# A change to a kernel

A Trainium2 kernel in raw Bass. Each change is traced through the code before it is run; then its result is given, and at the end why.

## The inputs

The reference program's inputs, by name, type and shape:

~~~text
L0_attn_x: float32 [4, 1024, 256]
L0_attn_w_q: float32 [256, 256]
L0_attn_w_k: float32 [256, 64]
L0_attn_w_v: float32 [256, 64]
L0_attn_w_o: float32 [256, 256]
L0_attn_attn_norm_w: float32 [256]
L0_attn_moe_norm_w: float32 [256]
L0_attn_gate_w: float32 [256, 8]
L0_attn_w1: float32 [8, 256, 128]
L0_attn_w3: float32 [8, 256, 128]
L0_attn_w2: float32 [8, 128, 256]
L0_ffn_gate_w: float32 [704, 256]
L0_ffn_up_w: float32 [704, 256]
L0_ffn_down_w: float32 [256, 704]
L0_ffn_gate_s: float32 [704]
L0_ffn_up_s: float32 [704]
L0_ffn_down_s: float32 [256]
~~~

## The kernel

This version passes the check below. Parts that the changes do not touch are left out, as marked.

~~~python
from contextlib import ExitStack
import numpy as np
import concourse.bass as bass
from concourse import mybir
P = 128
F32 = mybir.dt.float32
F32R = mybir.dt.float32r
BF16 = mybir.dt.bfloat16
ALU = mybir.AluOpType
ACT = mybir.ActivationFunctionType
AX_X = mybir.AxisListType.X
B, L, D = 4, 1024, 256
NH, NKV, HD = 16, 4, 16
NE, INTER = 8, 128
FI = 704
EPS = 1e-5
SCALE = HD ** -0.5
ROPE_BASE = 10000.0
TILES = L // P
CH = 512
CHUNKS = L // CH
CT = CH // P
KD = D // P
FM = -(-FI // P)
FIP = FM * P
GH = NH // NKV
QK = (NH + NKV) * HD
QKV = QK + NKV * HD
NEG = -1e30
# ... lines 30 to 33 left out
VW = 32
# ... lines 35 to 42 left out
def attention_plan():
# ... lines 44 to 46 left out
    for g in range(NKV):
        for c in range(CHUNKS):
            steps = (c + 1) * CT
            ahead = [("max", g + 1, c, u) for u in range(len(smax_units(c)))] if g + 1 < NKV else []
            for kt in range(steps):
# ... lines 52 to 65 left out
                lo, hi = len(ahead) * kt // steps, len(ahead) * (kt + 1) // steps
# ... lines 67 to 70 left out
NORM_JOBS = 4
# ... lines 72 to 86 left out
EARLY_FROM, EARLY = 6, 6
def early_steps(plan, j):
    lead = [s for s in plan if s[0] != "score"][:next(n for n, s in enumerate(plan) if s[0] == "score")]
    part = lead[EARLY * (j - EARLY_FROM):EARLY * (j - EARLY_FROM + 1)] if j >= EARLY_FROM else []
# ... lines 91 to 104 left out
class Count:
    def __init__(self, sem, per, base=0):
        self.sem, self.per, self.base = sem, per, base
    def at(self, b, k):
        return b * self.per + (k + self.base)
def build(nc, x, w_q, w_k, w_v, w_o, attn_w, moe_w, gate_w, w1, w3, w2,
# ... lines 111 to 128 left out
    with ctx:
        def sb(name, shape, dt):
            return ctx.enter_context(nc.sbuf_tensor(name, shape, dt))
        def sem(name):
            return ctx.enter_context(nc.semaphore(name))
        def count(name, per, base=0):
            return Count(sem(name), per, base)
        def pair(name, shape):
            return [sb(name + "_hi", shape, F32R), sb(name + "_lo", shape, F32R)]
        wqkv = pair("wqkv", [P, KD, QKV])
        wo = pair("wo", [P, KD, D])
        wg1 = pair("wg1", [P, KD, NE, INTER])
        wu3 = pair("wu3", [P, KD, NE, INTER])
        wd2 = pair("wd2", [P, NE, D])
        wgate = pair("wgate", [P, KD, P])
        fgate = pair("fgate", [P, KD, FIP])
        fup = pair("fup", [P, KD, FIP])
        fdown = pair("fdown", [P, FM, D])
        scale_g = sb("scale_g", [P, FM], F32)
        scale_u = sb("scale_u", [P, FM], F32)
        norm_a = sb("norm_a", [P, KD], F32)
        norm_m = sb("norm_m", [P, KD], F32)
        ident = sb("ident", [P, P], F32)
        identb = sb("identb", [P, P], BF16)
        causal = sb("causal", [P, P], BF16)
        pick = sb("pick", [P, NE, P], BF16)
        cos_t = sb("cos_t", [P, TILES, HD], F32)
        sin_t = sb("sin_t", [P, TILES, HD], F32)
        ramp = sb("ramp", [P, CT, NE], F32)
        half_neg = sb("half_neg", [P, 8], F32)
        xr = sb("xr", [P, 4, D], F32)
        st6 = sb("st6", [P, 4, 6], F32)
        mv = sb("mv", [P, TILES, 2], F32)
        rstd = sb("rstd", [P, TILES], F32)
        nmr = sb("nmr", [P, TILES], F32)
# ... lines 164 to 166 left out
        gsil = sb("gsil", [P, TILES, D], F32)
        vt = sb("vt", [P, TILES, NKV, VW], F32)
# ... lines 169 to 177 left out
        rt = sb("rt", [P, 8, CT, NE], F32)
        rs = sb("rs", [P, 10, CT], F32)
        cpart = sb("cpart", [P, CT, 3, NE], BF16)
        cT = sb("cT", [P, CHUNKS, CH], BF16)
        def shared(*stages):
            made, sizes = [], []
            for stage in stages:
                with ExitStack() as here:
                    got, size = [], 0
                    for name, shape, dt in stage:
                        got.append(here.enter_context(nc.sbuf_tensor(name, shape, dt)))
                        size += int(np.prod(shape[1:])) * (2 if dt == BF16 else 4)
                made.append(got)
                sizes.append(size)
            ctx.enter_context(nc.sbuf_tensor("hold_" + stages[0][0][0], [P, max(sizes)], mybir.dt.uint8))
            return made
        ((stage_w,), (qs, ks), (aoT_hi, aoT_lo, x1, hm, lgT, sgm, gu_hi, gu_lo)) = shared(
            [("stage_w", [P, 4, 2048], F32)],
            [("qs", [P, NH, L], BF16), ("ks", [P, NKV, L], BF16)],
            [("aoT_hi", [P, KD, CH], F32R), ("aoT_lo", [P, KD, CH], F32R), ("x1", [P, TILES, D], F32),
             ("hm", [P, CT, D], F32), ("lgT", [NE, CHUNKS, CH], F32), ("sgm", [P, 2, CH], F32),
             ("gu_hi", [P, 3, CH], F32R), ("gu_lo", [P, 3, CH], F32R)])
        ((pexp,), (xn, sgf, hd_hi, hd_lo)) = shared(
            [("pexp", [P, 4, 2, CH], F32)],
            [("xn", [P, CT, D], F32), ("sgf", [P, 2, CH], F32),
# ... lines 203 to 206 left out
        ((ao, ot), (qk, ra, rb, parts)) = shared(
            [("ao", [P, TILES, D], F32), ("ot", [P, 2, CH], F32)],
            [("qk", [P, 2, QK], F32), ("ra", [P, 2, QK], F32), ("rb", [P, 2, QK], F32),
             ("parts", [P, 2, 3, QK], BF16)])
        aoT, gu, hd, hmT = [aoT_hi, aoT_lo], [gu_hi, gu_lo], [hd_hi, hd_lo], [hmT_hi, hmT_lo]
        ps_spare = ctx.enter_context(nc.psum_tensor("ps_spare", [P, 2, 512], F32))
        ps_main = ctx.enter_context(nc.psum_tensor("ps_main", [P, 4, 512], F32))
        ps_acc = ctx.enter_context(nc.psum_tensor("ps_acc", [P, 2, 512], F32))
        w_in = [sem(f"w_in{i}") for i in range(4)]
        norm_in = sem("norm_in")
        small_in = sem("small_in")
        w_scaled = sem("w_scaled")
        w_hi_done = sem("w_hi_done")
        w_lo_done = sem("w_lo_done")
        consts = sem("consts")
        pchain0 = sem("pchain0")
        x_in = [count(f"x_in{i}", 16 * 3 * TILES // 4, 16 * TILES // 4) for i in range(4)]
        x_used = count("x_used", 2 * TILES, TILES)
        st_done = count("st_done", CHUNKS, CHUNKS)
        rstd_done = count("rstd_done", CHUNKS, CHUNKS)
        ratt_done = count("ratt_done", CHUNKS, CHUNKS)
        xt_ps = count("xt_ps", NORM_JOBS, NORM_JOBS)
        xhi_done = count("xhi_done", NORM_JOBS, NORM_JOBS)
        xlo_done = count("xlo_done", NORM_JOBS, NORM_JOBS)
        qkv_ps = count("qkv_ps", TILES)
# ... lines 232 to 238 left out
        fg_ps = count("fg_ps", CHUNKS * FM)
        fu_ps = count("fu_ps", CHUNKS * FM)
        fsil_done = count("fsil_done", CHUNKS * FM)
        fh_done = count("fh_done", CHUNKS * FM)
        fhi_done = count("fhi_done", CHUNKS * FM)
        flo_done = count("flo_done", CHUNKS * FM)
        fd_ps = count("fd_ps", CHUNKS * FM)
# ... lines 246 to 276 left out
        N_EX = CHUNKS * NE
# ... lines 278 to 287 left out
        fin_done = count("fin_done", 2 * CHUNKS, 1)
        out_sem = count("out_sem", 16 * 2 * CHUNKS, 1)
# ... lines 290 to 293 left out
        x_v = x.rearrange("b (t p) d -> b p t d", p=P)
        out_v = out.rearrange("b (t p) d -> b p t d", p=P)
        staged = [
            ("wqkv", wqkv, KD * QKV, "norm_a"),
            ("fgate", fgate, KD * FIP, None),
            ("fup", fup, KD * FIP, None),
            ("fdown", fdown, FM * D, "down"),
            ("wo", wo, KD * D, None),
            ("wgate", wgate, KD * P, "norm_m"),
            ("wg1", wg1, KD * NE * INTER, "norm_m"),
            ("wu3", wu3, KD * NE * INTER, "norm_m"),
            ("wd2", wd2, NE * D, None),
        ]
        LOADS = {"wqkv": 3, "fgate": 1, "fup": 1, "fdown": 3, "wo": 1, "wgate": 1,
                 "wg1": KD, "wu3": KD, "wd2": 1}
        SLOT_OF = {name: n % 4 for n, (name, *_) in enumerate(staged)}
        ds_b = ao[:, 0, :]
        def landed(name):
            n = [s[0] for s in staged].index(name)
            return 16 * sum(LOADS[staged[m][0]] for m in range(n % 4, n + 1, 4))
        def flat(t):
            return t[:, :, :].rearrange("p a b -> p (a b)") if len(t.shape) == 3 else \
                t[:, :, :, :].rearrange("p a b c -> p (a b c)")
        def turned(half, src):
            views = []
            for k in range(KD):
# ... lines 320 to 330 stand in the diff
        def wait_apart(eng, sem, value):
            if not isinstance(value, int):
                value = eng.to_reg(value)
                eng.wait_ge(consts, 1)
            eng.wait_ge(sem, value)
# ... lines 336 to 363 stand in the diff
                    v = s.rearrange("p (k n) -> p k n", k=KD)
                    sp.dma_start(v[:, :, 0:NH * HD], w_q.rearrange("(k p) n -> p k n", p=P)).then_inc(i, 16)
# ... lines 366 to 377 stand in the diff
                    sp.dma_start(ds_b, fd_s.rearrange("(a n) -> a n", a=1).to_broadcast([P, D])).then_inc(i, 16)
# ... lines 379 to 385 stand in the diff
                    w = w1 if name == "wg1" else w3
                    v = s.rearrange("p (k e n) -> p k e n", k=KD, e=NE)
                    for k in range(KD):
                        sp.dma_start(v[:, k, :, :], w[:, k * P:(k + 1) * P, :].rearrange("e p n -> p e n")).then_inc(i, 16)
                else:
                    sp.dma_start(s.rearrange("p (e n) -> p e n", e=NE), w2.rearrange("e p n -> p e n")).then_inc(i, 16)
            def load_x(b, n, last):
                if n < 4:
                    wait_apart(sp, fin_done.sem, fin_done.at(b, 0))
                    wait_apart(sp, x_used.sem, x_used.at(b, 0))
                elif n < 2 * TILES + 4:
                    wait_apart(sp, x_used.sem, x_used.at(b, n - 3))
                else:
                    wait_apart(sp, fin_done.sem, fin_done.at(b, (n - 2 * TILES - 4) // 2 + 1))
                ahead = 1 if TILES <= n < 2 * TILES and not last else 0
                i = n % TILES
                sp.dma_start(xr[:, n % 4, :], x_v[b + ahead, :, i, :] if isinstance(b, int) else
                             x_v[bass.ds(b + ahead, 1), :, i, :].rearrange("a p d -> (a p) d"))\
                    .then_inc(x_in[n % 4].sem, 16)
            def body(b, last):
                for n in range(4):
                    load_x(b, n, last)
                sp.wait_ge(w_lo_done, len(staged))
                wait_apart(sp, fin_done.sem, fin_done.at(b, 0))
                wait_apart(sp, out_sem.sem, out_sem.at(b, 0))
                for c in range(CHUNKS):
                    wait_apart(sp, parts_out.sem, parts_out.at(b, (c + 1) * CT))
                    for a in range(2):
                        for t, (qp, kp) in enumerate(TERMS):
                            r, x = slice(t * HD, (t + 1) * HD), slice(c * CH, (c + 1) * CH)
                            row = kp % 2 * NKV * HD
                            if a == 0:
                                sp.dma_start(ks[r, :, x], qkT[row:row + NKV * HD, 6 + kp // 2, x])\
# ... lines 419 to 421 left out
                for s in plan:
                    if s[0] == "mrow":
                        _, g, c = s
# ... lines 425 to 429 left out
                for i in range(0, TILES, 2):
                    wait_apart(sp, fin_done.sem, fin_done.at(b, i // 2 + 1))
# ... lines 432 to 435 left out
                        out_v[bass.ds(b, 1), :, i:i + 2, :].rearrange("a p t d -> (a p) t d")
                    sp.dma_start(dst, x1[:, i:i + 2, :]).then_inc(out_sem.sem, 16)
            with sp.Fori(0, B - 1) as b:
                body(b, False)
            body(B - 1, True)
# ... lines 441 to 474 stand in the diff
                link(nc.gpsimd.tensor_scalar(ptmp[:, 0:CT], mv[:, t, 1], EPS, None, ALU.add))
                link(nc.gpsimd.tensor_tensor(rstd[:, t], ptmp[:, 0:CT], half_neg[:, 0:CT], ALU.pow))
                link(nc.gpsimd.tensor_tensor(nmr[:, t], mv[:, t, 0], rstd[:, t], ALU.mult))
                nc.gpsimd.tensor_scalar(nmr[:, t], nmr[:, t], -1.0, None, ALU.mult).then_inc(rstd_done.sem, 1)
                link(nc.gpsimd.tensor_tensor(ptmp[:, 4:8], rstd[:, t], rstd[:, t], ALU.mult))
                link(nc.gpsimd.tensor_tensor(ptmp[:, 4:8], ptmp[:, 4:8], mv[:, t, 1], ALU.mult))
                link(nc.gpsimd.tensor_scalar(ptmp[:, 4:8], ptmp[:, 4:8], EPS, None, ALU.add))
                nc.gpsimd.tensor_tensor(ratt[:, t], ptmp[:, 4:8], half_neg[:, 0:CT], ALU.pow)\
# ... lines 483 to 492 stand in the diff
                    k[0] += 1
                    ins.then_inc(pchain, 1)
                    wait_apart(pool, pchain, b * PCHAIN + k[0])
                def rope(i):
                    pool.wait_ge(qkv_out.sem, qkv_out.at(b, i + 1))
                    if i >= 2:
                        pool.wait_ge(parts_done.sem, parts_done.at(b, i - 1))
                    cos = cos_t[:, i, :].rearrange("p (a r h) -> p a r h", a=1, h=1)
                    for o, s in zip(blocks(ra[:, i % 2, :]), blocks(qk[:, i % 2, :])):
                        last = nc.gpsimd.tensor_tensor(o, s, cos.to_broadcast(list(o.shape)), ALU.mult)
                    last.then_inc(ra_done.sem, 1)
                def pool_side(steps):
                    for kind, *at in steps:
                        if kind == "hm":
                            c, = at
                            pool.wait_ge(st2_done.sem, st2_done.at(b, c + 1))
                            link(nc.gpsimd.tensor_tensor(ptmp2[:, c, :], mv2[:, c, :, 0], mv2[:, c, :, 0], ALU.mult))
# ... lines 510 to 513 left out
                        elif kind == "stats":
                            factors(b, at[0], link)
                def ones_below_k():
                    pool.wait_ge(w_lo_done, len(staged))
                    pool.wait_ge(fin_done.sem, fin_done.at(b, 0))
                    wait_apart(pool, out_sem.sem, out_sem.at(b, 0))
# ... lines 520 to 523 left out
                for j in range(CHUNKS * FM):
# ... lines 525 to 532 left out
                    nc.gpsimd.tensor_tensor(hd_lo[:, j % 2, :], sgf[:, j % 2, :], hd_hi[:, j % 2, :].bitcast(F32),
                                            ALU.subtract).then_inc(flo_done.sem, 1)
                d = 0
                for s in late:
                    pool_side([s])
                    if s[0] == "score" and s[3] >= s[2] * CT:
                        for pr in range(2):
# ... lines 540 to 542 left out
                            nc.gpsimd.affine_select(out=v, in_=v, compare_op=ALU.is_ge, fill=0.0, base=0,
                                                    pattern=[[0, 2], [1, P]], channel_multiplier=-1)\
                                .then_inc(tri_done.sem, 1)
                            d += 1
                for n in range(N_EX):
# ... lines 548 to 551 left out
                    nc.gpsimd.tensor_tensor(gu_lo[:, n % 3, :], sgm[:, n % 2, :], gu_hi[:, n % 3, :].bitcast(F32),
                                            ALU.subtract).then_inc(mlo_done.sem, 1)
# ... lines 554 to 556 left out
                body(b)
        @block.scalar
        def _(act):
            def take_norm(b, q, bank):
                c, k = divmod(q, KD)
# ... lines 562 to 582 stand in the diff
                    act.wait_ge(qkv_ps.sem, qkv_ps.at(b, i + 1))
                    if i >= 2:
                        act.wait_ge(ra_done.sem, ra_done.at(b, i - 1))
                        act.wait_ge(rb_done.sem, rb_done.at(b, i - 1))
                    if i == 0:
                        act.wait_ge(ratt_done.sem, ratt_done.at(b, 0))
                    nc.scalar.activation(qk[:, i % 2, :], ps_spare[:, 0, 0:QK], ACT.Copy, scale=ratt[:, i:i + 1])
                    nc.scalar.activation(vt[:, i, :, 0:HD],
                                         ps_spare[:, 0, QK:QKV].rearrange("p (h e) -> p h e", e=HD),
                                         ACT.Copy, scale=ratt[:, i:i + 1]).then_inc(qkv_out.sem, 1)
                def take_parts(i):
# ... lines 594 to 596 left out
                    nc.scalar.activation(qkT[:, 0:7, t], v[:, 0:7, :], ACT.Copy)
                    nc.scalar.activation(qkT[0:NKV * HD, 7, t], v[0:NKV * HD, 7, :], ACT.Copy)\
                        .then_inc(parts_out.sem, 1)
                def ffn_tail(c):
                    act.wait_ge(fd_ps.sem, fd_ps.at(b, (c + 1) * FM))
                    nc.scalar.activation(gsil[:, c * CT:(c + 1) * CT, :].rearrange("p t d -> p (t d)"),
# ... lines 603 to 606 left out
                for j in range(CHUNKS * FM):
                    c, m = divmod(j, FM)
# ... lines 609 to 615 left out
                    nc.scalar.activation(sgf[:, j % 2, :], ps_main[:, j % 2, :], ACT.Silu, scale=scale_g[:, m:m + 1])\
# ... lines 617 to 626 left out
                    nc.scalar.activation(hd_hi[:, j % 2, :], sgf[:, j % 2, :], ACT.Copy).then_inc(fhi_done.sem, 1)
                ffn_tail(CHUNKS - 1)
                def act_side(steps):
                    for kind, *at in steps:
# ... lines 631 to 637 left out
                        elif kind == "hmt":
                            c, k = at
                            act.wait_ge(hmt_ps.sem, hmt_ps.at(b, c * KD + k + 1))
                            nc.scalar.activation(hmT[0][:, k, c * CH:(c + 1) * CH], ps_spare[:, side_bank(c, k), :],
                                                 ACT.Copy).then_inc(hmhi_done.sem, 1)
                        elif kind == "lg":
                            c, = at
                            act.wait_ge(lg_ps.sem, lg_ps.at(b, c + 1))
                            nc.scalar.activation(lgT[:, c, :], ps_spare[0:NE, side_bank(c, 0), :], ACT.Copy)\
# ... lines 647 to 651 left out
                        elif kind == "ct_out":
                            c, = at
                            act.wait_ge(ct_ps.sem, ct_ps.at(b, c + 1))
                            nc.scalar.activation(cT[0:3 * NE, c, :],
                                                 ps_spare[0:3 * NE, side_bank(c, 0), :].bitcast(BF16)[:, 0:CH], ACT.Copy)\
                                .then_inc(ct_done.sem, 1)
                        elif kind == "xt":
                            take_norm(b, at[0], 1)
                for s in late:
                    act_side([s])
                    if s[0] == "score":
                        _, g, c, kt = s
                        q0 = max(0, kt - c * CT) * P
                        w = CH - q0
                        for pr in range(2):
# ... lines 667 to 670 left out
                            nc.scalar.activation(pexp[:, n % 4, :, 0:w], ps_main[:, 2 * pr:2 * pr + 2, 0:w], ACT.Exp,
                                                 scale=SCALE).then_inc(exp_done.sem, 1)
                    if s[0] == "value" and s[3] == (s[2] + 1) * CT - 1:
                        _, g, c, kt = s
# ... lines 675 to 678 left out
                        nc.scalar.activation(ot[:, h % 2, :], ps_acc[:, h % 2, :], ACT.Copy).then_inc(ot_done.sem, 1)
                for n in range(N_EX):
# ... lines 681 to 687 left out
                    if n >= 3:
                        act.wait_ge(md_ps.sem, md_ps.at(b, n - 2))
                    nc.scalar.activation(gu_hi[:, n % 3, :], sgm[:, n % 2, :], ACT.Copy).then_inc(mhi_done.sem, 1)
                    act_side(BESIDE_EXPERTS.get((n, "b"), []))
            with act.Fori(0, B) as b:
# ... lines 693 to 713 stand in the diff
                t = slice(c * CH, (c + 1) * CH)
                dve.wait_ge(xhi_done.sem, xhi_done.at(b, q + 1))
                nc.vector.tensor_tensor(xnT[1][:, k, t], ps_spare[:, bank, :], xnT[0][:, k, t].bitcast(F32),
                                        ALU.subtract).then_inc(xlo_done.sem, 1)
            linked = [0]
            def link(ins, wait):
# ... lines 720 to 757 stand in the diff
                    k[0] += 1
                    ins.then_inc(dchain, 1)
                    if wait:
                        wait(dve, dchain, b * DCHAIN + k[0])
                    else:
                        dve.wait_ge(dchain, b * DCHAIN + k[0])
                def got_x(n):
                    dve.wait_ge(x_in[n % 4].sem, x_in[n % 4].at(b, 16 * (n // 4 + 1)))
                def rope(i):
# ... lines 767 to 769 left out
                    for n, s in pair:
                        sn = sin_t[:, n, :].rearrange("p (a e two h) -> p a e two h", a=1, two=2, h=1)
                        dve.wait_ge(qkv_out.sem, qkv_out.at(b, n + 1))
                        for dst, src in zip(blocks(rb[:, s, :]), blocks(qk[:, s, :])):
                            dst, src = (v.rearrange("p a (e two) h -> p a e two h", two=2) for v in (dst, src))
                            for o in range(2):
                                d = dst[:, :, :, o, :]
                                last = nc.vector.tensor_tensor(d, src[:, :, :, 1 - o, :],
                                                               sn[:, :, :, o, :].to_broadcast(list(d.shape)), ALU.mult)
# ... lines 779 to 789 left out
                    for n, s in pair:
                        last = nc.vector.tensor_tensor(rb[:, s, :], ra[:, s, :], parts[:, s, 0, :], ALU.subtract)
# ... lines 792 to 795 left out
                    for n, s in pair:
                        nc.vector.tensor_tensor(parts[:, s, 2, :], rb[:, s, :], parts[:, s, 1, :], ALU.subtract)\
                            .then_inc(parts_done.sem, 1)
                def spare_step(s):
                    if s[0] == "max":
                        _, g, c, u = s
# ... lines 802 to 822 left out
                    elif s[0] == "mrow":
                        _, g, c = s
# ... lines 825 to 830 left out
                    elif s[0] == "turn":
                        _, g, c = s
                        dve.wait_ge(max_ps.sem, max_ps.at(b, spare[s] + 1))
                        src = ps_spare[:, bank_of(s), :].rearrange("p (t j e) -> p t j e", t=CT, j=GH)
# ... lines 835 to 843 left out
                for j in range(CHUNKS * FM):
# ... lines 845 to 851 left out
                    nc.vector.scalar_tensor_tensor(out=sgf[:, j % 2, :], in0=ps_main[:, 2 + j % 2, :],
                                                   scalar=scale_u[:, m:m + 1], in1=sgf[:, j % 2, :],
                                                   op0=ALU.mult, op1=ALU.mult).then_inc(fh_done.sem, 1)
# ... lines 855 to 858 left out
                def route(c, part):
# ... lines 860 to 869 left out
                    elif part == 1:
# ... lines 871 to 874 left out
                        nc.vector.tensor_tensor(rs[:, 4, :], rs[:, 2, :], rs[:, 0, :], ALU.subtract).then_inc(d_done.sem, 1)
# ... lines 876 to 880 left out
                    elif part == 3:
# ... lines 882 to 891 left out
                        link(nc.vector.tensor_tensor(rt[:, 0], rt[:, 7], cpart[:, :, 0, :], ALU.subtract))
                        link(nc.vector.tensor_copy(cpart[:, :, 1, :], rt[:, 0]))
                        nc.vector.tensor_tensor(cpart[:, :, 2, :], rt[:, 0], cpart[:, :, 1, :], ALU.subtract)\
                            .then_inc(cp_done.sem, 1)
                def add_moe(c):
                    dve.wait_ge(md_ps.sem, md_ps.at(b, (c + 1) * NE))
# ... lines 898 to 902 left out
                def finish(c, u):
# ... lines 904 to 907 left out
                    link(nc.vector.tensor_tensor(v, v, gsil[:, i:i + 2, :].rearrange("p t d -> p (t d)"), ALU.mult))
                    n = 2 * TILES + i
                    got_x(n)
                    got_x(n + 1)
                    nc.vector.tensor_tensor(v, v, xr[:, n % 4:n % 4 + 2, :].rearrange("p t d -> p (t d)"), ALU.add)\
                        .then_inc(fin_done.sem, 1)
                def dve_side(steps):
                    for kind, *at in steps:
                        if kind == "ao":
                            c, k = at
                            dve.wait_ge(aohi_done.sem, aohi_done.at(b, c * KD + k + 1))
                            nc.vector.tensor_tensor(aoT[1][:, k, :], ps_spare[:, side_bank(c, k), :],
                                                    aoT[0][:, k, :].bitcast(F32), ALU.subtract)\
# ... lines 921 to 923 left out
                        elif kind == "hm":
# ... lines 925 to 928 left out
                            for t in range(CT):
                                last = nc.vector.tensor_scalar(hm[:, t, :], x1[:, c * CT + t, :], r2[:, c, t:t + 1],
                                                               None, ALU.mult)
                            last.then_inc(hm_done.sem, 1)
                        elif kind == "hmt":
# ... lines 934 to 936 left out
                            nc.vector.tensor_tensor(hmT[1][:, k, t], ps_spare[:, side_bank(c, k), :],
                                                    hmT[0][:, k, t].bitcast(F32), ALU.subtract)\
                                .then_inc(hmlo_done.sem, 1)
                        elif kind == "route":
                            route(*at)
# ... lines 942 to 948 stand in the diff
                            norm_low(b, at[0], 1)
                        elif kind == "add":
                            add_moe(at[0])
                        elif kind == "finish":
                            finish(*at)
                def residual(c, u):
                    i = c * CT + 2 * u
                    for n in (i, i + 1):
                        got_x(n)
                        nc.vector.tensor_scalar(x1[:, n, :], xr[:, n % 4, :], rstd[:, n:n + 1], nmr[:, n:n + 1],
                                                ALU.mult, ALU.add).then_inc(x_used.sem, 1)
                    dve.wait_ge(x_used.sem, x_used.at(b, i + 2))
# ... lines 961 to 964 left out
                    nc.vector.bn_stats(st6[:, 2 * u, :], x1[:, i, :])
                    last = nc.vector.bn_stats(st6[:, 2 * u + 1, :], x1[:, i + 1, :])
                    if u:
                        link(last, wait_apart)
                        for t in range(CT):
                            last = nc.vector.bn_aggr(mv2[:, c, t, :], st6[:, t, :])
# ... lines 971 to 974 left out
                for n in range(N_EX):
# ... lines 976 to 979 left out
                    nc.vector.tensor_tensor(sgm[:, s, :], ps_main[:, 2 + s, :], sgm[:, s, :], ALU.mult)\
# ... lines 981 to 983 left out
                    nc.vector.tensor_tensor(sgm[:, s, :], ps_spare[:, 0, :], sgm[:, s, :], ALU.mult)\
# ... lines 985 to 993 left out
        def _(pe):
            def three(out_ap, a, bb, a_sel, b_sel, ks, first=True, last=True):
                todo = [(k, x, y) for k in ks for x, y in ((0, 0), (0, 1), (1, 0))]
                for n, (k, x, y) in enumerate(todo):
# ... lines 998 to 1000 left out
            def turn_norm(b, q, bank):
                c, k = divmod(q, KD)
                pe.wait_ge(x_used.sem, x_used.at(b, TILES + (c + 1) * CT))
                for t in range(CT):
# ... lines 1005 to 1015 stand in the diff
                    if i == 0:
                        pe.wait_ge(xlo_done.sem, xlo_done.at(b, 0))
                    else:
                        pe.wait_ge(qkv_out.sem, qkv_out.at(b, i))
                    three(ps_spare[:, 0, 0:QKV], xnT, wqkv, lambda t, k: t[:, k, i * P:(i + 1) * P],
                          lambda t, k: t[:, k, :], range(KD)).then_inc(qkv_ps.sem, 1)
                def turn_parts(i):
# ... lines 1023 to 1026 left out
                    for p in range(3):
                        for h in range(2):
                            nc.tensor.transpose(o[:, (2 * p + h) * P:(2 * p + h + 1) * P],
                                                parts[:, i % 2, p, h * P:(h + 1) * P], identb[:, :])
                        row = p % 2 * NKV * HD
                        last = nc.tensor.transpose(o[row:row + NKV * HD, (6 + p // 2) * P:(7 + p // 2) * P],
                                                   parts[:, i % 2, p, NH * HD:QK], identb[:, :])
# ... lines 1034 to 1041 left out
                def spare_step(s):
                    if s[0] == "max":
                        _, g, c, u = s
# ... lines 1045 to 1050 left out
                        for n, j in enumerate(heads):
# ... lines 1052 to 1056 left out
                            if diag:
                                ins = nc.tensor.matmul(o[:, kn - P:kn], identb[:, :], causal[:, :], start=False,
                                                       stop=True, skip_group_check=True)
                        ins.then_inc(max_ps.sem, 1)
                    elif s[0] == "mrow":
                        _, g, c = s
# ... lines 1063 to 1065 left out
                        for t in range(CT):
                            ins = nc.tensor.transpose(o[:, t * P:(t + 1) * P],
                                                      mpart[:, c, t, :, :].rearrange("p n j -> p (n j)"), identb[:, :])
                        ins.then_inc(max_ps.sem, 1)
                    elif s[0] == "turn":
                        _, g, c = s
# ... lines 1072 to 1078 left out
                def pe_side(steps):
                    for kind, *at in steps:
                        if kind == "ao":
                            c, k = at
                            if c == 0:
                                pe.wait_ge(max_used.sem, max_used.at(b, N_SPARE - 1))
                                if k == 0:
                                    pe.wait_ge(w_lo_done, len(staged))
# ... lines 1087 to 1144 left out
                def down(j, between):
# ... lines 1146 to 1161 left out
                for j in range(CHUNKS * FM):
# ... lines 1163 to 1167 left out
                    three(ps_main[:, j % 2, :], fgate, xnT, w_of, x_of, range(KD)).then_inc(fg_ps.sem, 1)
# ... lines 1169 to 1176 left out
                    three(ps_main[:, 2 + j % 2, :], fup, xnT, w_of, x_of, range(KD)).then_inc(fu_ps.sem, 1)
# ... lines 1178 to 1184 left out
                for s in [m for seg in segments(late) for m in micro_steps(seg)]:
                    if s[0] == "score":
                        _, g, c, kt, pr = s
# ... lines 1188 to 1196 left out
                        elif n == 0:
                            pe.wait_ge(fh_done.sem, fh_done.at(b, CHUNKS * FM))
# ... lines 1199 to 1204 left out
                    elif s[0] == "value":
                        _, g, c, kt, pr = s
# ... lines 1207 to 1228 left out
                def gate(n):
                    c, e = divmod(n, NE)
                    if n == 0:
                        pe.wait_ge(w_lo_done, len(staged))
# ... lines 1233 to 1287 left out
def rope_tables():
    half = HD // 2
# ... lines 1290 to 1293 left out
def kernel(**inputs):
# ... lines 1295 to 1300 left out
    for name in _INS:
# ... lines 1302 to 1304 left out
        args.append(nc.dram_tensor(f"in_{name}_dram", a.shape, _mybir.dt.from_np(a.dtype), kind="ExternalInput").ap())
    for name, a in zip(("cos", "sin"), rope_tables()):
        arrays[f"in_{name}_dram"] = a
        args.append(nc.dram_tensor(f"in_{name}_dram", a.shape, _mybir.dt.from_np(a.dtype), kind="ExternalInput").ap())
# ... lines 1309 to 1312 left out
~~~

## The check

Each version is built for the chip and then run in the instruction-level simulator with its race detector on. The run must end, and the outputs must be finite and agree with the reference within bounds. A version can fail by a data race, a semaphore race, a deadlock, NaN or inf, wrong values, a read of memory that it has not written, or a refusal by the build. The simulator fills memory that was never written with NaN and refuses most reads of bytes that still belong to an earlier tile.

## Change 1, to the kernel above

~~~diff
--- before.py
+++ after.py
@@ -320,11 +320,19 @@
                 i, o = src[:, k * QKV:(k + 1) * QKV], half[:, k, :]
                 for a in range(2):
                     c = slice(a * P, (a + 1) * P)
-                    views.append((o[:, c].rearrange("p (r h) -> p r h", r=HD), i[:, c].rearrange("p (h r) -> p r h", r=HD)))
+                    views.append((o[:, c].rearrange("p (r h) -> p r h", r=HD), i[:, c].rearrange("p (h r) -> p r h", r=HD), k))
                 c = slice(NH * HD, QK)
-                views.append((o[:, c].rearrange("p (r h) -> p r h", r=HD), i[:, c].rearrange("p (h r) -> p r h", r=HD)))
-                views.append((o[:, QK:QKV], i[:, QK:QKV]))
+                views.append((o[:, c].rearrange("p (r h) -> p r h", r=HD), i[:, c].rearrange("p (h r) -> p r h", r=HD), k))
+                views.append((o[:, QK:QKV], i[:, QK:QKV], k))
             return views
+        def split_views(name, half, src):
+            if name == "wqkv":
+                return [(o, i, norm_a[:, k:k + 1]) for o, i, k in turned(half, src)]
+            if name in ("wgate", "wg1", "wu3"):
+                n = src.shape[1] // KD
+                return [(flat(half)[:, k * n:(k + 1) * n], src[:, k * n:(k + 1) * n], norm_m[:, k:k + 1])
+                        for k in range(KD)]
+            return [(flat(half), src, None)]
         def blocks(t):
             return (t[:, 0:NH * HD].rearrange("p (a r h) -> p a r h", a=2, r=HD),
                     t[:, NH * HD:QK].rearrange("p (a r h) -> p a r h", a=1, r=HD))
@@ -336,28 +344,32 @@
         block = ctx.enter_context(nc.Block())
         @block.sync
         def _(sp):
+            for i in range(4):
+                sp.dma_start(xr[:, i, :], x_v[0, :, i, :]).then_inc(x_in[i].sem, 16)
             sp.dma_start(norm_a[:, :], attn_w.rearrange("(k p) -> p k", p=P),
                          allow_slow_non_contiguous=True).then_inc(norm_in, 16)
             sp.dma_start(norm_m[:, :], moe_w.rearrange("(k p) -> p k", p=P),
                          allow_slow_non_contiguous=True).then_inc(norm_in, 16)
-            sp.dma_start(cos_t[:, :, :], cos2.rearrange("(t p) n -> p t n", p=P)).then_inc(small_in, 16)
-            sp.dma_start(sin_t[:, :, :], sin2.rearrange("(t p) n -> p t n", p=P)).then_inc(small_in, 16)
+            def second_chunk():
+                for i in range(4):
+                    sp.dma_start(gsil[:, i, :], x_v[0, :, 4 + i, :]).then_inc(x_in[i].sem, 16)
+            def small():
+                sp.dma_start(cos_t[:, :, :], cos2.rearrange("(t p) n -> p t n", p=P)).then_inc(small_in, 16)
+                sp.dma_start(sin_t[:, :, :], sin2.rearrange("(t p) n -> p t n", p=P)).then_inc(small_in, 16)
+                for t, s in ((scale_g, fg_s), (scale_u, fu_s)):
+                    sp.dma_start(t[:, 0:FM - 1], s[0:(FM - 1) * P].rearrange("(m p) -> p m", p=P),
+                                 allow_slow_non_contiguous=True).then_inc(small_in, 16)
+                    n = FI - (FM - 1) * P
+                    sp.dma_start(t[0:n, FM - 1:FM], s[(FM - 1) * P:FI].rearrange("(m p) -> p m", m=1),
+                                 allow_slow_non_contiguous=True).then_inc(small_in, 16)
             sp.wait_ge(consts, 1)
-            for t, s in ((scale_g, fg_s), (scale_u, fu_s)):
-                sp.dma_start(t[:, 0:FM - 1], s[0:(FM - 1) * P].rearrange("(m p) -> p m", p=P),
-                         allow_slow_non_contiguous=True).then_inc(small_in, 16)
-                n = FI - (FM - 1) * P
-                sp.dma_start(t[0:n, FM - 1:FM], s[(FM - 1) * P:FI].rearrange("(m p) -> p m", m=1),
-                         allow_slow_non_contiguous=True).then_inc(small_in, 16)
-            for i in range(4):
-                sp.dma_start(xr[:, i, :], x_v[0, :, i, :]).then_inc(x_in[i].sem, 16)
             for n, (name, _, cols, _) in enumerate(staged):
                 s = stage_w[:, n % 4, 0:cols]
                 i = w_in[n % 4]
-                if n == 4:
-                    for t in range(4, TILES):
-                        sp.wait_ge(x_used.sem, t - 3)
-                        sp.dma_start(xr[:, t - 4, :], x_v[0, :, t, :]).then_inc(x_in[t - 4].sem, 16)
+                if n == 1:
+                    second_chunk()
+                elif n == 4:
+                    small()
                 if n >= 4:
                     sp.wait_ge(w_lo_done, n - 3)
                 if name == "wqkv":
@@ -366,12 +378,10 @@
                     sp.dma_start(v[:, :, NH * HD:QK], w_k.rearrange("(k p) n -> p k n", p=P)).then_inc(i, 16)
                     sp.dma_start(v[:, :, QK:QKV], w_v.rearrange("(k p) n -> p k n", p=P)).then_inc(i, 16)
                 elif name in ("fgate", "fup"):
-                    sp.wait_ge(consts, 1 + SLOT_OF[name])
                     v = s.rearrange("p (k n) -> p k n", k=KD)
                     w = fg_w if name == "fgate" else fu_w
                     sp.dma_start(v[:, :, 0:FI], w.rearrange("(k p) n -> p k n", p=P)).then_inc(i, 16)
                 elif name == "fdown":
-                    sp.wait_ge(consts, 4)
                     v = s.rearrange("p (m n) -> p m n", m=FM)
                     sp.dma_start(v[:, 0:FM - 1, :], fd_w[0:(FM - 1) * P, :].rearrange("(m p) n -> p m n", p=P)).then_inc(i, 16)
                     sp.dma_start(v[0:FI - (FM - 1) * P, FM - 1, :], fd_w[(FM - 1) * P:FI, :]).then_inc(i, 16)
@@ -379,7 +389,7 @@
                 elif name == "wo":
                     sp.dma_start(s.rearrange("p (k n) -> p k n", k=KD), w_o.rearrange("(k p) n -> p k n", p=P)).then_inc(i, 16)
                 elif name == "wgate":
-                    sp.wait_ge(consts, 6)
+                    sp.wait_ge(consts, 4)
                     sp.dma_start(s.rearrange("p (k n) -> p k n", k=KD)[:, :, 0:NE],
                                  gate_w.rearrange("(k p) n -> p k n", p=P)).then_inc(i, 16)
                 elif name in ("wg1", "wu3"):
@@ -441,34 +451,22 @@
             sp.wait_ge(out_sem.sem, out_sem.at(B, 0))
         @block.gpsimd
         def _(pool):
-            v = stage_w
+            def stage(name, k):
+                return stage_w[:, SLOT_OF[name], 0:k * (FIP if k == KD else D)].rearrange("p (k n) -> p k n", k=k)
+            for name in ("fgate", "fup"):
+                nc.gpsimd.memset(stage(name, KD)[:, :, FI:FIP], 0.0)
+            nc.gpsimd.memset(stage("fdown", FM)[:, FM - 1, :], 0.0)
             nc.gpsimd.memset(scale_g[:, :], 0.0)
             nc.gpsimd.memset(scale_u[:, :], 0.0).then_inc(consts, 1)
-            nc.gpsimd.memset(v[:, 1, 0:KD * FIP], 0.0).then_inc(consts, 1)
-            nc.gpsimd.memset(v[:, 2, 0:KD * FIP], 0.0).then_inc(consts, 1)
-            nc.gpsimd.memset(v[:, 3, 0:FM * D], 0.0).then_inc(consts, 1)
             n = [0]
             def link(ins):
                 n[0] += 1
                 ins.then_inc(pchain0, 1)
                 pool.wait_ge(pchain0, n[0])
-            nc.gpsimd.memset(ident[:, :], 0.0).then_inc(fin_done.sem, 1)
-            nc.gpsimd.memset(identb[:, :], 0.0).then_inc(out_sem.sem, 1)
-            nc.gpsimd.memset(causal[:, :], 0.0)
             nc.gpsimd.memset(half_neg[:, :], -0.5).then_inc(moe_added.sem, 1)
-            nc.gpsimd.memset(vt[:, :, :, :], 1.0)
-            nc.gpsimd.memset(cT[:, :, :], 0.0)
-            link(nc.gpsimd.memset(pick[:, :, :], 0.0))
-            for m in (ident, identb):
-                nc.gpsimd.affine_select(out=m[:, :], in_=m[:, :], compare_op=ALU.not_equal, fill=1.0, base=0,
-                                        pattern=[[-1, P]], channel_multiplier=1)
-            nc.gpsimd.affine_select(out=causal[:, :], in_=causal[:, :], compare_op=ALU.is_ge, fill=NEG, base=0,
-                                    pattern=[[-1, P]], channel_multiplier=1)
-            for part in range(3):
-                link(nc.gpsimd.affine_select(out=pick[:, :, :], in_=pick[:, :, :], compare_op=ALU.not_equal, fill=1.0,
-                                             base=-part * NE, pattern=[[-1, NE], [0, P]], channel_multiplier=1))
-            nc.gpsimd.iota(ramp[:, :, :], pattern=[[0, CT], [-1, NE]], base=NE, channel_multiplier=0,
-                           allow_small_or_imprecise_dtypes=True).then_inc(consts, 1)
+            link(nc.gpsimd.memset(ident[:, :], 0.0))
+            nc.gpsimd.affine_select(out=ident[:, :], in_=ident[:, :], compare_op=ALU.not_equal, fill=1.0, base=0,
+                                    pattern=[[-1, P]], channel_multiplier=1).then_inc(consts, 1)
             def factors(b, c, link):
                 t = slice(c * CT, (c + 1) * CT)
                 wait_apart(pool, st_done.sem, st_done.at(b, c + 1))
@@ -483,10 +481,28 @@
                     .then_inc(ratt_done.sem, 1)
             for c in range(CHUNKS):
                 factors(-1, c, link)
+            nc.gpsimd.memset(identb[:, :], 0.0).then_inc(out_sem.sem, 1)
+            nc.gpsimd.memset(causal[:, :], 0.0).then_inc(fin_done.sem, 1)
+            nc.gpsimd.memset(vt[:, :, :, :], 1.0)
+            nc.gpsimd.memset(cT[:, :, :], 0.0)
+            link(nc.gpsimd.memset(pick[:, :, :], 0.0))
+            nc.gpsimd.affine_select(out=identb[:, :], in_=identb[:, :], compare_op=ALU.not_equal, fill=1.0, base=0,
+                                    pattern=[[-1, P]], channel_multiplier=1)
+            nc.gpsimd.affine_select(out=causal[:, :], in_=causal[:, :], compare_op=ALU.is_ge, fill=NEG, base=0,
+                                    pattern=[[-1, P]], channel_multiplier=1)
+            for part in range(3):
+                link(nc.gpsimd.affine_select(out=pick[:, :, :], in_=pick[:, :, :], compare_op=ALU.not_equal, fill=1.0,
+                                             base=-part * NE, pattern=[[-1, NE], [0, P]], channel_multiplier=1))
+            nc.gpsimd.iota(ramp[:, :, :], pattern=[[0, CT], [-1, NE]], base=NE, channel_multiplier=0,
+                           allow_small_or_imprecise_dtypes=True).then_inc(consts, 1)
             pool.wait_ge(w_lo_done, SLOT_OF["wgate"] + 1)
-            nc.gpsimd.memset(v[:, SLOT_OF["wgate"], 0:KD * P], 0.0).then_inc(consts, 1)
+            nc.gpsimd.memset(stage_w[:, SLOT_OF["wgate"], 0:KD * P], 0.0).then_inc(consts, 1)
+            pool.wait_ge(w_hi_done, len(staged))
+            cols = NE * D
+            nc.gpsimd.tensor_tensor(flat(wd2[1]), stage_w[:, SLOT_OF["wd2"], 0:cols], flat(wd2[0]).bitcast(F32),
+                                    ALU.subtract).then_inc(w_lo_done, 1)
+            pool.wait_ge(w_lo_done, len(staged))
             pool.wait_ge(small_in, 16 * 6)
-            pool.wait_ge(consts, 6)
             def body(b):
                 k = [0]
                 def link(ins):
@@ -562,21 +578,24 @@
                 act.wait_ge(xt_ps.sem, xt_ps.at(b, q + 1))
                 nc.scalar.activation(xnT[0][:, k, c * CH:(c + 1) * CH], ps_spare[:, bank, :], ACT.Copy)\
                     .then_inc(xhi_done.sem, 1)
-            for q in range(NORM_JOBS):
-                take_norm(-1, q, q % 2)
-            act.wait_ge(norm_in, 16 * 2)
-            for n, (name, halves, cols, scale) in enumerate(staged):
-                if scale:
-                    act.wait_ge(w_scaled, sum(1 for s in staged[:n + 1] if s[3]))
+            def high(n):
+                name, halves, cols, _ = staged[n]
+                if name == "fdown":
+                    act.wait_ge(w_scaled, 1)
                 else:
                     act.wait_ge(w_in[n % 4], landed(name))
-                src = stage_w[:, n % 4, 0:cols]
-                if name == "wqkv":
-                    for o, i in turned(halves[0], src):
-                        last = nc.scalar.activation(o, i, ACT.Copy)
-                else:
-                    last = nc.scalar.activation(flat(halves[0]), src, ACT.Copy)
+                for o, i, factor in split_views(name, halves[0], stage_w[:, n % 4, 0:cols]):
+                    last = nc.scalar.activation(o, i, ACT.Copy, scale=1.0 if factor is None else factor)
                 last.then_inc(w_hi_done, 1)
+            act.wait_ge(norm_in, 16 * 2)
+            high(0)
+            take_norm(-1, 0, 0)
+            take_norm(-1, 1, 1)
+            high(1)
+            take_norm(-1, 2, 0)
+            take_norm(-1, 3, 1)
+            for n in range(2, len(staged)):
+                high(n)
             act.wait_ge(small_in, 16 * 6)
             def body(b):
                 def take_qkv(i):
@@ -693,21 +712,21 @@
                 body(b)
         @block.vector
         def _(dve):
-            def stats(c, got, link):
+            def stats(c, src, got, link):
                 for t in range(CT):
                     got(c * CT + t)
-                    last = nc.vector.bn_stats(st6[:, t, :], xr[:, t, :])
+                    last = nc.vector.bn_stats(st6[:, t, :], src[:, t, :])
                 link(last, wait_apart)
                 for t in range(CT):
                     last = nc.vector.bn_aggr(mv[:, c * CT + t, :], st6[:, t, :])
                 last.then_inc(st_done.sem, 1)
-            def normalise(b, c):
+            def normalise(b, c, src=xr):
                 dve.wait_ge(rstd_done.sem, rstd_done.at(b, c + 1))
                 if c:
                     dve.wait_ge(xt_ps.sem, xt_ps.at(b, KD))
                 for t in range(CT):
                     i = c * CT + t
-                    nc.vector.tensor_scalar(xn[:, t, :], xr[:, t, :], rstd[:, i:i + 1], nmr[:, i:i + 1],
+                    nc.vector.tensor_scalar(xn[:, t, :], src[:, t, :], rstd[:, i:i + 1], nmr[:, i:i + 1],
                                             ALU.mult, ALU.add).then_inc(x_used.sem, 1)
             def norm_low(b, q, bank):
                 c, k = divmod(q, KD)
@@ -720,38 +739,41 @@
                 linked[0] += 1
                 ins.then_inc(dchain0, 1)
                 wait(dve, dchain0, linked[0])
-            for c in range(CHUNKS):
-                stats(c, lambda t: dve.wait_ge(x_in[t % 4].sem, 16 * (t // 4 + 1)), link)
-                normalise(-1, c)
-                norm_low(-1, KD * c, 0)
-                norm_low(-1, KD * c + 1, 1)
-            dve.wait_ge(norm_in, 16 * 2)
-            scaled = 0
-            for n, (name, halves, cols, scale) in enumerate(staged):
-                s = stage_w[:, n % 4, 0:cols]
-                dve.wait_ge(w_in[n % 4], landed(name))
-                if scale == "down":
-                    v = s.rearrange("p (m n) -> p m n", m=FM)
+            def low(n):
+                name, halves, cols, _ = staged[n]
+                src = stage_w[:, n % 4, 0:cols]
+                if name == "fdown":
+                    v = src.rearrange("p (m n) -> p m n", m=FM)
+                    dve.wait_ge(w_in[n % 4], landed(name))
                     nc.vector.tensor_tensor(v, v, ao[:, 0:1, :].to_broadcast([P, FM, D]), ALU.mult)\
                         .then_inc(w_scaled, 1)
-                    scaled += 1
-                elif scale:
-                    half = cols // KD
-                    t = norm_a if scale == "norm_a" else norm_m
-                    for k in range(KD):
-                        v = s[:, k * half:(k + 1) * half]
-                        last = nc.vector.tensor_scalar(v, v, t[:, k:k + 1], None, ALU.mult)
-                    last.then_inc(w_scaled, 1)
-                    scaled += 1
                 dve.wait_ge(w_hi_done, n + 1)
-                if name == "wqkv":
-                    for (o, i), (hi, _) in zip(turned(halves[1], s), turned(halves[0], s)):
+                for (o, i, factor), (hi, _, _) in zip(split_views(name, halves[1], src), split_views(name, halves[0], src)):
+                    if factor is None:
                         last = nc.vector.tensor_tensor(o, i, hi.bitcast(F32), ALU.subtract)
-                else:
-                    last = nc.vector.tensor_tensor(flat(halves[1]), s, flat(halves[0]).bitcast(F32), ALU.subtract)
+                    else:
+                        last = nc.vector.scalar_tensor_tensor(out=o, in0=i, scalar=factor, in1=hi.bitcast(F32),
+                                                              op0=ALU.mult, op1=ALU.subtract)
                 last.then_inc(w_lo_done, 1)
+            def first_x(t):
+                dve.wait_ge(x_in[t % 4].sem, 16 * (t // 4 + 1))
+            stats(0, xr, first_x, link)
+            dve.wait_ge(st_done.sem, 1)
+            stats(1, gsil, first_x, link)
+            dve.wait_ge(norm_in, 16 * 2)
+            low(0)
+            normalise(-1, 0)
+            norm_low(-1, 0, 0)
+            norm_low(-1, 1, 1)
+            normalise(-1, 1, gsil)
+            low(1)
+            norm_low(-1, 2, 0)
+            norm_low(-1, 3, 1)
+            for n in range(2, len(staged) - 1):
+                low(n)
+            dve.wait_ge(w_lo_done, len(staged))
             dve.wait_ge(small_in, 16 * 6)
-            dve.wait_ge(consts, 6)
+            dve.wait_ge(consts, 4)
             def body(b):
                 k = [0]
                 def link(ins, wait=None):
@@ -942,7 +964,7 @@
                         elif kind == "last":
                             spare_step(last_turn)
                         elif kind == "stats":
-                            stats(at[0], lambda t: got_x(TILES + t), link)
+                            stats(at[0], xr, lambda t: got_x(TILES + t), link)
                         elif kind == "norm":
                             normalise(b, at[0])
                         elif kind == "xt":
@@ -1005,11 +1027,12 @@
                     last = nc.tensor.transpose(ps_spare[:, bank, t * P:(t + 1) * P], xn[:, t, k * P:(k + 1) * P],
                                                ident[:, :])
                 last.then_inc(xt_ps.sem, 1)
-            pe.wait_ge(consts, 5)
+            pe.wait_ge(consts, 2)
             for q in range(NORM_JOBS):
                 if q >= 2:
                     pe.wait_ge(xlo_done.sem, q - 1)
                 turn_norm(-1, q, q % 2)
+            pe.wait_ge(consts, 3)
             pe.wait_ge(w_lo_done, 4)
             def body(b):
                 def project(i):
~~~

### Trace

1. Hunks in order.
   - `turned` yields a third item `k`, and new `split_views` gives (out, in, factor).
   - SP: the `xr` loads go first. New `second_chunk()` loads x tiles 4 to 7 into `gsil` on `x_in[i]`, and `small()` moves to n == 4. The consts waits for the staged pads go, and wgate waits for consts 4.
   - Pool: it clears only the pads, builds `ident` early, runs `factors` before the other constants, and takes over the low half of `wd2`.
   - ACT: `high(n)` scales while splitting and is interleaved with `take_norm`.
   - DVE: `low(n)` uses `scalar_tensor_tensor`, `stats` and `normalise` take a source, and n = 8 is dropped.
   - PE waits for consts 2, then 3.

2. consts count. Increments are `scale_u` memset 1, `ident` select 2, `iota` 3, wgate memset 4. SP waits 1 and 4, PE 2 and 3, DVE 4. All increments come from Pool. `identb`, `vt`, `cT`, `pick` and `causal` all precede the iota on Pool, and each Q7 core takes its instructions in order, so value 3 covers them. PE passes 3 before `body`, and ACT writes `vt` only after `qkv_ps`.

3. Pads. `stage("fgate", KD)` spans 2*768 = 1536 columns and clears 704:768 of each k; the DMA writes 0:704. For fdown the whole row FM-1 is cleared, and a DMA later writes partitions 0 to 63 of it (704 - 640 = 64). Could that DMA precede the memset? `sp.wait_ge(consts, 1)` stands before the staged loop, and the memsets precede the counted one on the same cores. Every read column is written.

4. Scaling operands. `nc.scalar.activation(o, i, ACT.Copy, scale=...)` takes a [P,1] fp32 scale, a form the ScalarE engine accepts. `norm_in` reaches 32 before `high(0)` and before `low(0)`. DVE forms i*factor - hi from the unscaled stage, so the stage is never written except by the fdown multiply, which increments `w_scaled` to 1; `high(3)` waits for that 1, and `low(3)` then waits for `w_hi_done` 4. Widths agree: wgate n = 256/2 = 128, wg1 n = 1024.

5. Low half of `wd2` on Pool. Index 8 is slot 0, cols 8*256 = 2048. Pool waits `w_hi_done` 9, which needs the wd2 load, which SP issues after `w_lo_done` 5. Could Pool's increment meet a smaller wait on `w_lo_done`? The waits are 1 to 5 (SP), 2 (Pool), 4 (PE) and 9. Pool's increment comes after DVE's fifth, so waits up to 5 are met by DVE alone, and 9 needs all nine. No ambiguity there. The operands are all SBUF, legal for GpSimd.

6. Cycle hunt. ACT: high 0, norms 0 and 1, high 1, norms 2 and 3, high 2 to 8. DVE: stats 0 and 1, low 0, normalise 0, lows 0 and 1, normalise 1, low 1, lows 2 and 3, low 2 to 7. `high(0)` needs only the wqkv and norm loads, so `low(0)` goes through. Normalise 0 raises `x_used` to 4, and PE turns q = 0, 1 (`x_used.at(-1, 12)` = -16+12+8 = 4). Normalise 1 needs `xt_ps` 2, then `x_used` is 8 and PE turns q = 2 after `xlo_done` 1. `factors` needs `st_done` 1 and 2, both early. wgate waits for consts 4, which needs `w_lo_done` 2, given by low 1. No cycle appears.

7. Buffer reuse in the prologue. `st6` is rewritten by `stats(1, gsil, ...)`; `dve.wait_ge(st_done.sem, 1)` closes the aggregation reads first. `xn` is rewritten only after `xt_ps` 2. `gsil` is next written by `ffn_tail`, which follows `fd_ps`, downstream of the norm transposes that needed normalise 1. `xr` is reloaded in `body` after `x_used` 8.

8. Now the removed waits. The old loop did `sp.wait_ge(x_used.sem, t - 3)` before the DMA of tile t, so the second DMA on `x_in[t - 4]` was issued only after the first had landed and been consumed. The new `second_chunk()` writes `gsil`, so the buffer needs no such wait. Does the semaphore need one?

9. Trace `x_in[0]`. SP issues `xr[:, 0, :]` with +16, the other xr loads, two norm loads, `wait_ge(consts, 1)`, three wqkv loads. At n == 1 `second_chunk()` issues `gsil[:, 0, :]` with another +16 on `x_in[0]`. The n >= 4 wait does not apply yet. The only wait between the two is consts 1, raised by Pool memsets that depend on no x load.

10. The consumer: `first_x(0)` is `dve.wait_ge(x_in[0].sem, 16)`, followed by `bn_stats` on `xr[:, 0, :]`. Two DMAs of 16 each can be outstanding, so 16 may be made of increments from both. The Trainium skill on DMA states that a semaphore counts up to 16 independently finishing engines, that two DMAs in flight sharing one semaphore can let a wait pass before the earlier has landed, and that completion is not FIFO per issuing engine. Issue order on the SP queue therefore does not close it.

11. Might another line order them? DVE's wait for 16 is not followed by anything SP waits for before `second_chunk()`; SP's first wait on DVE is `w_lo_done` 1 at n == 4. Nothing closes it. The same holds for `x_in[1]` to `x_in[3]`. The waits at 32 are totals, and sound.

12. Compare other shared counts: `w_in` waits for the sum of a slot's loads, with the next slot user behind `w_lo_done`; `small_in` waits 96, `norm_in` 32. Only the wait for 16 on `x_in[i]` is partial with a second DMA unordered against it.

13. Weighing: the deadlock, pad, scale and `wd2` suspicions close. The open fault is `x_in[i]` >= 16, which increments of the `xr` and `gsil` loads can both meet. The code permits it on every build and it comes early, at the first stats; the expected report is a semaphore race. The remaining doubt is whether the detector takes same-queue DMAs as ordered.

Verdict before the run: it fails with a semaphore race (chance of passing: 23 in 100).

### Result

The version failed with a semaphore race.

~~~text
SemaphoreRace: SP (I-62) increments semaphore 111:x_in0 from 16 to 32 and is not ordered after DVE (I-2259)'s wait for it >= 16, which can be met by SP (I-52) (incremented it to 16) and also by this update: on hardware the wait may pass after either.
~~~

## Trying a fix

Steps 9 to 11 found this fault. I-52 is the `xr` load that takes `x_in0` to 16, I-62 the `gsil` load that takes it to 32, and I-2259 the `first_x` wait. One SP wait per semaphore in `second_chunk()` must supply the missing order, for all four.

~~~diff
--- before.py
+++ after.py
@@ -353,4 +353,5 @@
             def second_chunk():
                 for i in range(4):
+                    sp.wait_ge(x_in[i].sem, 16)
                     sp.dma_start(gsil[:, i, :], x_v[0, :, 4 + i, :]).then_inc(x_in[i].sem, 16)
             def small():
~~~

Each `gsil` load now follows the full 16 of its `xr` load, so its increments come after those that the wait for 16 counts and cannot stand in for them. The `xr` loads wait on nothing, so the new SP waits cannot close a cycle, and no count changes. Other partial counts, `w_in` and `w_lo_done`, recount cleanly. The remaining risk is a second fault that this early report hid, in the moved constants or the shared `w_lo_done`. Chance of passing: 84 in 100.

The patched version passed the check.

The run confirms that an SP wait for the `xr` load orders the `gsil` load on each `x_in[i]`; the patched version was not run on a chip. The patch cures the fault and keeps the early loads. It gives up some overlap: SP issues each `gsil` load only after the `xr` load on the same semaphore has landed, and the staged loads from `n == 1` on only after all four `xr` loads have. Separate semaphores for the `gsil` loads would avoid those waits, with `first_x` and the base of `x_in` changed to match.

## Why change 1 failed

The deciding rule is the Trainium skill's on DMA: with two DMAs in flight on one semaphore, early engine completions of the later one can fill the count. A chip could be harmed (not run): `bn_stats` could read part of `xr` before it lands.

Before the change, `sp.wait_ge(x_used.sem, t - 3)` held the second load back until DVE had consumed the first tile.

The trace in hindsight. The trace's forecast was right. Steps 8 to 11 decided it, and they hold. The failing result settles the doubt in step 13: the checker does not accept the increments of two loads on one semaphore as ordered merely because both are issued from SP.

Step 6 is terse: in "lows 0 and 1, normalise 1, low 1, lows 2 and 3" the "lows" are `norm_low` calls and "low 1" is `low(1)`, and that is the order in the code. Step 2's list of `consts` waits is incomplete: `wait_apart` also holds `eng.wait_ge(consts, 1)` for register values, which does no harm here.

The patched version's pass agrees with steps 3 to 7, which found no fault in the pads, the scaling, the low half of `wd2`, the wait order or the buffer reuse.

To carry over. When a change removes a wait that held back a second DMA, check the semaphore as well as the buffer: a new destination does not separate two loads that still increment one semaphore with a partial wait on it.
